# A change to a kernel

A Trainium2 kernel in raw Bass. Each change is traced through the code before it is run; then its result is given, and at the end why.

## The inputs

From the reference program:

~~~python
kernel_name = 'mk_metaformer_d2_conv_nchw128_r2_4f5443'
~~~

The reference program's inputs, by name, type and shape:

~~~text
x: float32 [16, 64, 36, 100]
L0_conv_w_d: float32 [64, 64, 1, 9]
L0_conv_w_u: float32 [64, 64, 1, 9]
L0_conv_w_r: float32 [64, 64, 9, 1]
L0_conv_w_l: float32 [64, 64, 9, 1]
L0_ffn_gate_w: float32 [32, 64]
L0_ffn_gate_b: float32 [32]
L0_ffn_weight1: float32 [32, 65, 256]
L0_ffn_weight2: float32 [32, 257, 64]
L1_conv_w_d: float32 [64, 64, 1, 9]
L1_conv_w_u: float32 [64, 64, 1, 9]
L1_conv_w_r: float32 [64, 64, 9, 1]
L1_conv_w_l: float32 [64, 64, 9, 1]
L1_ffn_W: float32 [64, 64]
L1_ffn_V: float32 [64, 64]
L1_ffn_gamma: float32 [64]
L1_ffn_beta: float32 [64]
~~~

## The kernel

This version passes the check below. Parts that the changes do not touch are left out, as marked.

~~~python
import concourse.bass as bass
from concourse import mybir
from contextlib import ExitStack
B, C, H, W = 16, 64, 36, 100
HB = B // 2
S = H * W
HP, WP = H // 2, W // 2
SLOT = S // 2
HALF = (HB + 1) * SLOT
KT = 9
OFFS = (0, -2, -1, 1, 2)
NO = len(OFFS)
CH_ROWS = 4
CH = CH_ROWS * W
NCH = H // CH_ROWS
RING = 3
LANDED = 2 * 16
E, D1, HID, D2, TOPK = 32, C + 1, 256, 257, 8
NG = 4
TC = 120
NTC = S // TC
EDGE = 2
SPLIT_TAPS = 2 * 2 * NO * 128
SPLIT_LINES = 4 * HB * (WP + 2 * EDGE)
SEG = 30
BODY = 4
FILL_T = 5
FILLS = SEG // FILL_T
EPS_C, EPS_T, EPS_BN = 1e-6, 1e-5, 1e-5
GONE = -3e38
def metaformer(nc, x, conv_w, gate_w, gate_b, weight1, weight2, rnn_w, rnn_v, gamma, beta, out, t_dram, x1_dram, x2_dram):
    fp32, fp32r = mybir.dt.float32, mybir.dt.float32r
    ALU = mybir.AluOpType
    ACT = mybir.ActivationFunctionType
    ds = bass.ds
    with ExitStack() as ctx:
        def sb(name, shape):
            return ctx.enter_context(nc.sbuf_tensor(name, shape, fp32))
        def sem(name):
            return ctx.enter_context(nc.semaphore(name))
        img = sb("img", [128, 2 * HALF])
        with nc.sbuf_tensor("split", [128, SPLIT_TAPS + SPLIT_LINES], fp32r) as split:
            pass
        xl = sb("xl", [128, 2 * S])
        ring = sb("ring", [128, RING * CH])
        sq = sb("sq", [128, 2 * CH])
        sums = sb("sums", [128, RING * CH])
        rparts = ctx.enter_context(nc.sbuf_tensor("rparts", [128, 2 * CH], fp32r))
        rstd = sb("rstd", [128, CH])
        pick = sb("pick", [128, 254])
        spread = ctx.enter_context(nc.sbuf_tensor("spread", [128, 5 * 128], fp32r))
        taps = sb("taps", [128, 4 * NO * 128])
        tt = sums[0:TC, 0:RING * 384]
        tt_pool = sq[:, 0:128]
        pooled_bns = sb("pooled_bns", [128, B * E])
        pooled = pooled_bns[0:D1, :]
        bns = pooled_bns[:, 0:NG * 2 * NCH * 6]
        ident = sb("ident", [128, 128])
        centre = sb("centre", [128, 128])
        average = sq[:, 0:128]
        gate_lhg = sb("gate_lhg", [128, 2 * 128])
        gate = gate_lhg[:, :]
        gbias = sb("gbias", [128, 1])
        top8 = sb("top8", [128, TOPK])
        stat = sb("stat", [128, 8])
        lhg = gate_lhg[:, :]
        graw = sb("graw", [E, C])
        vt = sb("vt", [65, 64])
        wraw_r = sb("wraw_r", [64, 128])
        wbd = sb("wbd", [128, 128])
        gb = sb("gb", [64, 2])
        bnm = sb("bnm", [128, 16])
        fold = sb("fold", [128, 128])
        warm = sb("warm", [1, 1])
        idle = ctx.enter_context(nc.sbuf_tensor("idle", [128, 512], mybir.dt.bfloat16))
        eps = sb("eps", [128, 5])
        ones = sb("ones", [1, B])
        PS = [ctx.enter_context(nc.psum_tensor(f"ps{i}", [128, 512], fp32)) for i in range(8)]
        def half(buf, h):
            return buf[h * 64:(h + 1) * 64]
        wraw = xl[:, 0:2 * C * KT]
        wt = xl[0:64, 2 * C * KT:2 * C * KT + 2 * KT * 128].rearrange("p (a k s o) -> p a k s o", a=2, k=KT, s=2)
        hidden = xl[:, S + 1024:S + 2048]
        outt = xl[0:64, S + 2048:S + 2560]
        yb = xl[0:65, 0:BODY * SEG * B].rearrange("p (s b t) -> p s b t", s=BODY, b=B)
        x2b = xl[0:64, 1920:3840].rearrange("p (b t) -> p b t", b=B)
        ob = xl[0:64, 3840:5760].rearrange("p (b t) -> p b t", b=B)
        wsc = [xl[:, 5760 + h * 64:5824 + h * 64] for h in range(2)]
        wrow = xl[0:64, 5888:5952]
        stage = [xl[:, 5952 + j * SEG * HB:5952 + (j + 1) * SEG * HB].rearrange("p (t b) -> p t b", b=HB) for j in range(2)]
        taps_part = [split[:, p * 2 * NO * 128:(p + 1) * 2 * NO * 128] for p in range(2)]
        def split_line(h, part):
            n = HB * (WP + 2 * EDGE)
            a = SPLIT_TAPS + (2 * h + part) * n
            return split[:, a:a + n].rearrange("p (b j) -> p b j", b=HB)
        def line_pairs(h, part, d=0):
            return split_line(h, part)[:, :, EDGE + d:EDGE + d + WP]
        slots = img[:, :].rearrange("p (z b t) -> p z b t", z=2, b=HB + 1)
        lh = slots[:, 0, 1, 0:2 * NG * 128]
        def w1_at(e):
            if e < 28:
                return slots[0:D1, 0, 1 + 2 * (e // 7), (e % 7) * HID:(e % 7 + 1) * HID]
            b, a = (3, e - 28) if e < 31 else (5, 0)
            return slots[0:D1, 1, b, 16 * C + a * HID:16 * C + (a + 1) * HID]
        def w2_at(c, e):
            return slots[:, 1, 1 + 2 * (2 * c + e // 16), (e % 16) * C:(e % 16 + 1) * C]
        def b2_at(e, n=1):
            if e % 16 < 12:
                b, a = (7, 1)[e // 16], 16 * C + (e % 16) * C
            else:
                b, a = 5, 16 * C + HID + (e // 16) * 4 * C + (e % 16 - 12) * C
            return slots[0:1, 1, b, a:a + n * C]
# ... lines 113 to 142 left out
        top_max, top_found, exp_done, replaced, inverse, kept_top, prob_ready = (
            sem(n) for n in ("top_max", "top_found", "exp_done", "replaced", "inverse", "kept_top", "prob_ready"))
        prob_saved = sem("prob_saved")
        transposed, pool_mm, pool_kept, pool_tr, pool_read = (
            sem(n) for n in ("transposed", "pool_mm", "pool_kept", "pool_tr", "pool_read"))
        tt_ready = [sem(f"tt_ready{j}") for j in range(2)]
        ew_dma, hid_mm, hid_act, eo_mm, outt_ready, lh_zero, lh_tr, lh_ready, lhg_ready = (
            sem(n) for n in ("ew_dma", "hid_mm", "hid_act", "eo_mm", "outt_ready", "lh_zero", "lh_tr", "lh_ready", "lhg_ready"))
        rdma, rnn_t, rnn_w_ready, bn_pe, bn_dve, bn_step, rnn_ready = (
            sem(n) for n in ("rdma", "rnn_t", "rnn_w_ready", "bn_pe", "bn_dve", "bn_step", "rnn_ready"))
        bn_std = sem("bn_std")
        pool_done = sem("pool_done")
        passed = sem("passed")
        step_mm, step_y, seg_done, x2_in, added, out_st = (
            sem(n) for n in ("step_mm", "step_y", "seg_done", "x2_in", "added", "out_st"))
        staged, filled = sem("staged"), sem("filled")
        SPREAD = (PS[4], PS[7])
        STEPS = [H - 1, H - 2, W - 1, W - 2]
        LINES0 = [1, H, 2 * H - 1, 2 * H + W - 2]
        STEPS0 = [0, H - 1, 2 * H - 3, 2 * H + W - 4]
        LINES = 2 * H + 2 * W - 4
        assert LINES == LINES0[3] + STEPS[3]
        def nat(t):
            v = t if len(t.shape) == 3 else t.rearrange("b c h w -> b c (h w)")
            return v.rearrange("(h b) c t -> h c b t", h=2)
        def nat_all(t):
            return t.rearrange("b c t -> c b t")
        def rows_view(p, h):
            return img[p[0]:p[1], h * HALF:(h + 1) * HALF].rearrange("p (b r j) -> p b r j", r=H, j=WP)
        def cols_view(p, h):
            return img[p[0]:p[1], h * HALF:(h + 1) * HALF].rearrange("p (b r j) -> p b r j", r=W, j=HP)
        LOW, HIGH, ALL = (0, 64), (64, 128), (0, 128)
        SIDE = (LOW, HIGH)
        def shape_of(k):
            rows = k < 2
            view, n, pairs = (rows_view, H, WP) if rows else (cols_view, W, HP)
            if k % 2 == 0:
                return view, int(rows), (lambda s: s), (lambda s: s + 1), pairs
            return view, int(rows), (lambda s: s * -1 + (n - 1)), (lambda s: s * -1 + (n - 2)), pairs
        def each_step(eng, k, step):
            n, first = STEPS[k], sum(STEPS[:k])
            with eng.Fori(0, n // 2) as j:
                for u in range(2):
                    step(j * 2 + u, [PS[2 * ((first + u) % 2) + h] for h in range(2)])
            if n % 2:
                step(n - 1, [PS[2 * (first % 2) + h] for h in range(2)])
        SRC = [nat(x), nat(x), nat(t_dram), nat(x1_dram)]
        DST = [None, nat(t_dram), nat(x1_dram), nat(x2_dram)]
        EPS = [EPS_C, EPS_T, EPS_C, EPS_T]
        N2 = 2 * NCH
        def index(u, k):
            g, d, v = u
            return g * N2 + (d * N2 + v * NCH + k)
        def ring_use(u, k):
            g, d, v = u
            return g * (N2 // RING) + (d * N2 + v * NCH + k) // RING
        def units_before(u):
            g, d, v = u
            return g * 2 + (2 * d + v)
        def batch(i, u):
            g, d, v = u
            return g * 2 + (2 * d + v) if i != 2 else g * -2 + (HB - 1 - 2 * d - v)
        SCALE = NCH + 5
        PIECES = 2
        def behind(n, lag, units):
            k, j = n - lag, 0
            while k < 0:
                k, j = k + NCH, j + 1
            return units[j], k, (units + (None,))[j + 1]
# ... lines 212 to 228 left out
        def stat_rows(v, k):
            return 2 * v + k % 2, 2 * (k // 2)
        def token_pieces(k):
            a, b = k * CH, (k + 1) * CH
            if b <= SLOT:
                return [(0, 0, a, CH)]
            if a >= SLOT:
                return [(0, 1, a - SLOT, CH)]
            return [(0, 0, a, SLOT - a), (SLOT - a, 1, 0, b - SLOT)]
        def slot_tokens(z, b, a, m):
            return slots[:, z, ds(b, 1), a:a + m].rearrange("p b t -> p (b t)")
        def whole(b):
            return slots[:, :, ds(b, 1), :].rearrange("p z b t -> p z (b t)")
        spare = slots[:, :, HB, :]
        def own(eng):
            eng.sem_inc(passed, 1)
        NIT = S // (BODY * SEG)
        SLOT_SEGS = SLOT // SEG
        block = ctx.enter_context(nc.Block())
        def sp_norm(sp, i, meanwhile=None):
            st = ln[i]
            def turn(g, final=False):
# ... lines 251 to 253 left out
                def chunk(t, n, h):
                    v, k = n // NCH, n % NCH
                    return t[h, :, ds(at[v], 1), k * CH:(k + 1) * CH].rearrange("c b t -> c (b t)")
                for n in range(N2):
# ... lines 258 to 261 left out
                    else:
                        sp.wait_ge(st.summed, g * N2 + (n + 1))
                        for h in range(2):
                            sp.dma_start(chunk(DST[i], n, h), half(sums, h)[:, r * CH:(r + 1) * CH]).then_inc(st.stored[r], 16)
                    if not final or n + RING < N2:
                        for h in range(2):
# ... lines 268 to 281 left out
        def load_w1(sp, e0, n):
            slot = slots[0:D1, 0, 1 + 2 * (e0 // 7), 0:n * HID] if e0 < 28 else slots[0:D1, 1, 3 if n > 1 else 5, 16 * C:16 * C + n * HID]
            sp.dma_start(slot.rearrange("p (e h) -> p e h", e=n),
                         weight1[e0:e0 + n].rearrange("e d h -> d e h")).then_inc(ew_dma, 16)
        def load_b2(sp, e0, n):
            sp.dma_start(b2_at(e0, n).rearrange("p (e o) -> p e o", e=n),
                         weight2[e0:e0 + n, HID:D2, :].rearrange("e p o -> p e o")).then_inc(ew_dma, 16)
        def load_w2(sp, part):
            c, e0 = part // 2, 16 * (part % 2)
            sp.dma_start(slots[:, 1, 1 + 2 * part, 0:16 * C].rearrange("p (e o) -> p e o", e=16),
                         weight2[e0:e0 + 16, c * 128:(c + 1) * 128, :].rearrange("e p o -> p e o")).then_inc(ew_dma, 16)
# ... lines 293 to 305 left out
        def sp_taps(sp, l):
            for q in range(4):
                sp.dma_start(half(wraw, q % 2)[:, (q // 2) * C * KT:(q // 2 + 1) * C * KT],
                             conv_w[4 * l + q].rearrange("o i a b -> o (i a b)")).then_inc(wdma[l], 16)
        @block.sync
        def _(sp):
            sp.dma_start(graw[:, :], gate_w).then_inc(setup_dma, 16)
            for q in range(4):
                sp.dma_start(gbias[q * E:(q + 1) * E, :], gate_b.rearrange("(e a) -> e a", a=1)).then_inc(setup_dma, 16)
            sp_taps(sp, 0)
            sp.dma_start(wraw_r[:, 0:64], rnn_w).then_inc(rdma, 16)
            sp.dma_start(wraw_r[:, 64:128], rnn_v).then_inc(rdma, 16)
            sp.dma_start(gb[:, 0:1], gamma.rearrange("(e a) -> e a", a=1)).then_inc(rdma, 16)
            sp.dma_start(gb[:, 1:2], beta.rearrange("(e a) -> e a", a=1)).then_inc(rdma, 16)
            sp_norm(sp, 0)
            sp_norm(sp, 1, meanwhile=lambda: early_weights(sp))
            sp.wait_ge(pool_read, NG)
            sp_taps(sp, 1)
            sp_norm(sp, 2)
            sp_norm(sp, 3)
            sp.wait_ge(rnn_ready, 1)
            with sp.Fori(0, NIT) as i:
                sp.dma_start(x2b, nat_all(x2_dram)[:, :, ds(i * (BODY * SEG), BODY * SEG)]).then_inc(x2_in, 16)
                sp.wait_ge(added, i * BODY + 2 * BODY)
                sp.dma_start(nat_all(out.rearrange("b c h w -> b c (h w)"))[:, :, ds(i * (BODY * SEG), BODY * SEG)],
                             ob).then_inc(out_st, 16)
            sp.wait_ge(out_st, 16 * (NIT + 1))
        def stage_segment(pool, j, z, t):
            own(pool)
            pool.tensor_copy(stage[j].rearrange("p t b -> p b t"), slots[:, z, 0:HB, ds(t, SEG)]).then_inc(staged, 1)
        @block.gpsimd
        def _(pool):
            done = [0]
            def alone(ins):
                done[0] += 1
                ins.then_inc(pool_done, 1)
                pool.wait_ge(pool_done, done[0])
            for buf, value in ((ident, 0.0), (average, 0.0), (fold, 0.0), (gate, 0.0), (wbd, 0.0), (taps, 0.0), (ones, 1.0),
                               (pooled, 1.0), (idle, 0.0)):
                alone(pool.memset(buf[:, :], value))
            for n, value in enumerate(EPS + [EPS_BN]):
                alone(pool.memset(eps[:, n:n + 1], value))
            for h in range(2):
                alone(pool.memset(half(average, h)[:, h * 64:(h + 1) * 64], 1.0 / C))
            for base in (0, 64, -64):
                alone(pool.affine_select(out=fold[:, :], in_=fold[:, :], compare_op=ALU.not_equal, fill=0.5, base=base,
                                         pattern=[[-1, 128]], channel_multiplier=1))
            pool.affine_select(out=ident[:, :], in_=ident[:, :], compare_op=ALU.not_equal, fill=1.0, base=0,
                               pattern=[[-1, 128]], channel_multiplier=1).then_inc(consts, 1)
            alone(pool.memset(pick[:, :], 0.0))
            for h in range(2):
                alone(pool.memset(half(pick, h)[:, 126 + h:127 + h], 1.0 / C))
            ones_at = sums[:, 0:5 * 128]
            alone(pool.memset(ones_at, 0.0))
            pool.sem_inc(pick_ready, 1)
            for v in range(2):
                for k in range(NCH):
                    for h in range(2):
                        q, p = stat_rows(v, k)
                        part = ones_at[:, p * 64 + h * 64:p * 64 + (h + 1) * 64]
                        alone(pool.affine_select(out=part, in_=part, compare_op=ALU.not_equal, fill=1.0, base=-(32 * q + p + h),
                                                 pattern=[[0, 64]], channel_multiplier=1))
            pool.tensor_copy(spread[:, :], ones_at).then_inc(spread_ready, 1)
            with pool.Fori(0, NG) as g:
                pool.wait_ge(prob_ready, g * 2 + 2)
                own(pool)
                pool.tensor_copy(whole(2 * g), spare).then_inc(prob_saved, 1)
            pool.wait_ge(eo_mm, 1)
            pool.memset(lh, 0.0).then_inc(lh_zero, 1)
            pool.wait_ge(lh_ready, 1)
            pool.tensor_copy(lhg[:, :], lh[:, (NG - 1) * 256:NG * 256]).then_inc(lhg_ready, 1)
            with pool.Fori(0, NG - 1) as g:
                pool.wait_ge(ln[2].summed, g * N2 + N2)
                own(pool)
                pool.tensor_copy(lhg[:, :], lh[:, ds(g * -256 + (NG - 2) * 256, 256)]).then_inc(lhg_ready, 1)
            pool.wait_ge(rnn_ready, 1)
            for j in range(2):
                stage_segment(pool, j, 0, j * SEG)
            with pool.Fori(0, SLOT_SEGS // 2 - 1) as q:
                for j in range(2):
                    pool.wait_ge(filled, q * 2 + (j + 1))
                    stage_segment(pool, j, 0, q * (2 * SEG) + (j + 2) * SEG)
            with pool.Fori(0, SLOT_SEGS // 2) as q:
                for j in range(2):
                    pool.wait_ge(filled, q * 2 + (SLOT_SEGS - 1 + j))
                    stage_segment(pool, j, 1, q * (2 * SEG) + j * SEG)
            pool.wait_ge(filled, 2 * SLOT_SEGS - 1)
            stage_segment(pool, 0, 0, 0)
        def pe_taps(pe, l):
            pe.wait_ge(wdma[l], 64)
            wk = wraw.rearrange("p (a i k) -> p a k i", a=2, k=KT)
            for a in range(2):
                for k in range(KT):
                    if a == 1 and k % 4 == 0:
                        pe.wait_ge(wcp[l], k // 4 + 1)
                    last = pe.transpose(PS[4 + k // 4][0:64, (k % 4) * 128:(k % 4 + 1) * 128], wk[:, a, k, :], ident[:, :])
                    if k % 4 == 3 or k == KT - 1:
                        last.then_inc(wtr[l], 1)
        def pe_norm(pe, i, before=None, after=None, ending=None):
# ... lines 405 to 449 left out
        def pe_rows(pe, l, k):
            def step(s, banks):
                for h in range(2):
                    acc = banks[h][:, 0:HB * WP].rearrange("p (b j) -> p b j", b=HB)
                    def products(tap_part, line_part):
                        for d in OFFS:
                            t0 = (k * NO + d + 2) * 128
                            ins = pe.matmul(acc, taps_part[tap_part][:, t0:t0 + 128], line_pairs(h, line_part, d),
                                            start=(tap_part == line_part == 0 and d == OFFS[0]),
                                            stop=(line_part == 1 and d == OFFS[-1]))
                        return ins
# ... lines 461 to 466 left out
        def pe_columns(pe, l, k):
            view, s0, src, _, pairs = shape_of(k)
            with pe.Fori(0, STEPS[k]) as s:
                at = pe.snap(src(s))
                for h in range(2):
                    acc = PS[h][:, 0:HB * pairs].rearrange("p (b j) -> p b j", b=HB)
                    v = view(ALL, h)
                    pe.wait_ge(state[l][h], s + LINES0[k])
                    for n, d in enumerate(OFFS):
                        lo, hi = max(0, -d), min(pairs, pairs - d)
                        last = pe.matmul(acc[:, :, lo:hi], taps[:, (k * NO + d + 2) * 128:(k * NO + d + 3) * 128],
                                         v[:, s0:s0 + HB, ds(at, 1), lo + d:hi + d].rearrange("p b r j -> p b (r j)"),
                                         start=(n == 0), stop=(n == NO - 1))
                    last.then_inc(conv[l][h], 1)
        def pe_layer(pe, l):
            pe.wait_ge(taps_lo[l], 1)
            pe_rows(pe, l, 0)
            pe_rows(pe, l, 1)
            pe_columns(pe, l, 2)
            pe_columns(pe, l, 3)
        def logits(pe, u, k, prev):
            g, _, v = u
            if v == 0:
                return
            if k >= 2:
                pe.wait_ge(ln[1].taken, g * NCH + (k - 1))
            pe.wait_ge(ln[1].normed, index(u, k + 1))
            for v in range(2):
                last = pe.matmul(PS[5 + k % 2][:, 0:CH], gate[:, v * 128:(v + 1) * 128],
                                 xl[:, v * S + k * CH:v * S + (k + 1) * CH], start=(v == 0), stop=(v == 1))
            last.then_inc(ln[1].mixed, 1)
        def pooling(pe, g):
            for c in range(NTC + 2):
                if c in (0, NTC // 2):
                    pe.wait_ge(prob_ready, g * 2 + (c // (NTC // 2) + 1))
                    own(pe)
                if c < NTC:
                    bank = PS[5 + c % RING]
                    if c >= RING:
                        pe.wait_ge(tt_ready[(c - RING) % 2], g * (NTC // 2) + ((c - RING) // 2 + 1))
                    pe.transpose(bank[0:TC, 0:128], slots[:, c // (NTC // 2), HB, (c % (NTC // 2)) * TC:(c % (NTC // 2) + 1) * TC], ident[:, :])
                    for v in range(2):
                        last = pe.transpose(bank[0:TC, 128 + v * 128:256 + v * 128],
                                            xl[:, v * S + c * TC:v * S + (c + 1) * TC], ident[:, :])
                    last.then_inc(transposed, 1)
                if c >= 2:
# ... lines 513 to 519 left out
            pe.wait_ge(pool_kept, g + 1)
            own(pe)
            pe.transpose(PS[1][:, 0:128], tt_pool, ident[:, :]).then_inc(pool_tr, 1)
            pe.wait_ge(pool_read, g + 1)
        def mixture(pe, u, k):
            g, d, v = u
            n = v * NCH + k
            if n == 0:
                pe.wait_ge(lhg_ready, g + (d + 1))
            if n >= 2:
                pe.wait_ge(ln[2].summed, index(u, k - 1))
            for o, z, a, m in token_pieces(k):
                last = pe.matmul(PS[5 + n % 2][:, o:o + m], lhg[:, (1 - v) * 128:(2 - v) * 128],
                                 slot_tokens(z, g * -2 + (HB - 2 - 2 * d), a, m), start=True, stop=True)
            last.then_inc(ln[2].mixed, 1)
        def rnn_input(pe, u, k, prev):
            n = u[2] * NCH + k
            if k >= 2 or prev:
                pe.wait_ge(ln[3].taken, index(u, k - 1))
            pe.wait_ge(ln[3].normed, index(u, k + 1))
            for o, z, a, m in token_pieces(k):
                last = pe.matmul(PS[5 + n % 2][:, o:o + m], wbd[:, :], slot_tokens(z, batch(3, u), a, m), start=True, stop=True)
            last.then_inc(ln[3].mixed, 1)
        def fill_input(pe, j, part):
            h, t0 = part // FILLS, part % FILLS * FILL_T
            acc = PS[j][0:64, 0:SEG * B].rearrange("p (t b) -> p t b", b=B)
            for c in range(2):
                last = pe.matmul(acc[c * 32:(c + 1) * 32, t0:t0 + FILL_T, h * HB:(h + 1) * HB], wsc[h][:, c * 32:(c + 1) * 32],
                                 stage[j][:, t0:t0 + FILL_T, :], start=(part == 0), stop=True, skip_group_check=True)
            return last
        def keep_clock(pe, n):
            pe.matmul(PS[2][0:32, 0:n], idle[:, 0:32], idle[:, 0:n], start=True, stop=True)
        @block.tensor
        def _(pe):
            pe.wait_ge(consts, 1)
            pe.wait_ge(setup_dma, 80)
            pe.transpose(PS[7][0:C, 0:E], graw[:, :], ident[0:E, 0:E]).then_inc(gate_t, 1)
            pe.wait_ge(rdma, 64)
            pe.wait_ge(gate_ready, 1)
            for a in range(2):
                last = pe.transpose(PS[7][0:64, 64 + a * 64:128 + a * 64], wraw_r[:, a * 64:(a + 1) * 64], ident[0:64, 0:64])
            last.then_inc(rnn_t, 1)
            pe_taps(pe, 0)
            pe.wait_ge(wcp[0], 6)
            pe.wait_ge(centre_ready, 1)
            pe.wait_ge(pick_ready, 1)
            pe_norm(pe, 0)
# ... lines 567 to 571 left out
            for e in range(E):
                for c in range(2):
                    last = pe.matmul(PS[e // 16][:, (e % 16) * 32 + c * 16:(e % 16) * 32 + (c + 1) * 16],
                                     w1_at(e)[:, c * 128:(c + 1) * 128], pv[:, e, :], start=True, stop=True)
                if e % 16 == 15:
                    last.then_inc(hid_mm, 1)
            pe_taps(pe, 1)
            eo = PS[2][0:64, :].rearrange("p (b e) -> p e b", e=E)
            for e in range(E):
                if e % 16 == 0:
                    pe.wait_ge(hid_act, e // 16 + 1)
                for c in range(2):
                    pe.matmul(eo[:, e, :], w2_at(c, e), hidden[:, e * 32 + c * 16:e * 32 + (c + 1) * 16],
                              start=(c == 0), stop=False)
                last = pe.matmul(eo[:, e, :], b2_at(e), ones[:, 0:B], start=False, stop=True)
            last.then_inc(eo_mm, 1)
            pe.wait_ge(outt_ready, 1)
            for g in range(NG):
                last = pe.transpose(PS[3][:, g * 64:(g + 1) * 64], outt[:, g * 128:(g + 1) * 128], ident[0:64, 0:64])
            last.then_inc(lh_tr, 1)
            pe.wait_ge(wcp[1], 6)
            pe_norm(pe, 2, before=lambda u, k: mixture(pe, u, k))
            pe_layer(pe, 1)
            pe.wait_ge(rnn_w_ready, 1)
            pe_norm(pe, 3, after=lambda *at: rnn_input(pe, *at))
            pe.wait_ge(bn_dve, 1)
            pe.matmul(PS[7][:, 0:1], fold[:, :], bnm[:, 0:1], start=True, stop=True).then_inc(bn_pe, 1)
            pe.wait_ge(bn_dve, 2)
            pe.matmul(PS[7][:, 2:3], fold[:, :], bnm[:, 3:4], start=True, stop=True).then_inc(bn_pe, 1)
            pe.wait_ge(bn_dve, 3)
            pe.transpose(PS[7][0:64, 64:128], wrow, ident[0:64, 0:64])
            pe.transpose(PS[7][0:1, 128:192], bnm[0:64, 8:9], ident[0:64, 0:64]).then_inc(bn_pe, 1)
            pe.wait_ge(rnn_ready, 1)
            pe.wait_ge(staged, 1)
            for part in range(2 * FILLS):
                last = fill_input(pe, 0, part)
            last.then_inc(filled, 1)
            with pe.Fori(0, NIT) as i:
                for s in range(BODY):
                    for t in range(SEG):
                        n = s * SEG + t
                        if n == 0:
                            pe.wait_ge(step_y, BODY * SEG)
                            pe.sem_clear(step_y)
                        else:
                            pe.wait_ge(step_y, n)
                        if t == 0:
                            pe.sem_inc(seg_done, 1)
                        prev = yb[:, s, :, t - 1] if t else yb[:, (s - 1) % BODY, :, SEG - 1]
                        for c in range(2):
                            last = pe.matmul(PS[s % 2][c * 32:(c + 1) * 32, t * B:(t + 1) * B], vt[:, c * 32:(c + 1) * 32],
                                             prev, start=False, stop=True, skip_group_check=True)
                        last.then_inc(step_mm, 1)
                        if t < 2 * FILLS:
                            if t == 0:
                                pe.wait_ge(staged, i * BODY + (s + 2))
                            last = fill_input(pe, (s + 1) % 2, t)
                            if t == 2 * FILLS - 1:
                                last.then_inc(filled, 1)
                            keep_clock(pe, 512)
                        else:
                            keep_clock(pe, 512)
                            keep_clock(pe, 256)
            pe.wait_ge(step_y, BODY * SEG)
            pe.sem_inc(seg_done, 1)
        def split_taps(act, l):
            act.wait_ge(taps_ready[l], 1)
            act.wait_ge(ln[2 * l].normed, NG * N2)
            act.activation(taps_part[0], taps[:, 0:2 * NO * 128], ACT.Copy).then_inc(taps_hi[l], 1)
        def act_relayout(act, l):
            relayout(act, l, 1, lambda o, a: act.activation(o, a, ACT.Copy))
        def relayout(eng, l, h, move):
            eng.wait_ge(state[l][h], LINES0[2] - 1)
            eng.wait_ge(lo[l][h], LINES0[2] - 1)
            eng.sem_inc(relaid[l][h], 1)
            with eng.Fori(0, HB) as b:
                eng.wait_ge(relaid[l][h], b + 1)
                own(eng)
                for hp in range(2):
                    for wp in range(2):
# ... lines 652 to 654 left out
                last.then_inc(relaid[l][h], 1)
            eng.wait_ge(relaid[l][h], HB + 1)
            eng.sem_inc(state[l][h], 1)
        def act_norm(act, i, copy=False, ending=None):
            st = ln[i]
            def natural(u, k):
                r = k % RING
                if k >= RING or u[1] or u[2]:
                    act.wait_ge(st.stored[r], ring_use(u, k) * LANDED)
                    own(act)
                for h in range(2):
                    for hp in range(2):
                        dst = half(sums, h)[:, r * CH:(r + 1) * CH].rearrange("p (r w) -> p r w", w=W)[:, hp::2, :]
                        src = cols_view(SIDE[hp], h)[:, ds(batch(i, u), 1), :, k * (CH_ROWS // 2):(k + 1) * (CH_ROWS // 2)]
                        last = act.activation(dst, src.rearrange("p b w j -> p j (b w)"), ACT.Copy)
                last.then_inc(st.copied, 1)
            def phase(units):
                for n in range(NCH):
# ... lines 673 to 676 left out
                    if u:
# ... lines 678 to 681 left out
                        act.activation(sq[:, j * CH:(j + 1) * CH], PS[k % RING][:, 0:CH], ACT.Square).then_inc(st.squared, 1)
                        act.activation(xl[:, u[2] * S + k * CH:u[2] * S + (k + 1) * CH], PS[k % RING][:, 0:CH], ACT.Copy
                                       ).then_inc(st.kept, 1)
                    u, k, prev = behind(n, 3, units)
                    if u and k == NCH - 1:
                        act.wait_ge(st.var, index(u, NCH))
                        act.activation(half(rstd, u[2]), half(PS[3], u[2])[:, 0:CH], ACT.Sqrt, bias=half(eps, u[2])[:, i:i + 1]
                                       ).then_inc(st.std, 1)
            pipeline(act, i, phase, ending)
        def take_logits(act, g, k):
            act.wait_ge(ln[1].mixed, g * NCH + (k + 1))
            for o, z, a, m in token_pieces(k):
                last = act.activation(spare[:, z, a:a + m], PS[5 + k % 2][:, o:o + m], ACT.Identity, bias=gbias[:, 0:1])
            last.then_inc(ln[1].taken, 1)
        def route(act, g):
# ... lines 697 to 699 left out
            act.wait_ge(top_found, g + 1)
            own(act)
            act.activation(whole(2 * g), spare, ACT.Exp, bias=stat[:, 0:1], accum_out=stat[:, 1:2]).then_inc(exp_done, 1)
            sums_stored(act, g)
            for c in range(1, NTC, 2):
# ... lines 705 to 708 left out
            for v in range(2):
                for h in range(2):
                    last = act.activation(pooled[0:C, ds(g * 128 + (2 * v + h) * E, E)],
                                          half(PS[1], h)[:, v * 64 + h * E:v * 64 + (h + 1) * E], ACT.Copy)
            last.then_inc(pool_read, 1)
            act.wait_ge(prob_saved, g + 1)
            own(act)
        def sums_stored(eng, g):
            for r in range(RING):
                eng.wait_ge(ln[1].stored[r], g * (LANDED * N2 // RING) + LANDED * N2 // RING)
            own(eng)
        def take_transposed(eng, g, c, move):
            eng.wait_ge(transposed, g * NTC + (c + 1))
            if c >= RING:
                eng.wait_ge(pool_mm, g * NTC + (c - RING + 1))
            move(tt[:, (c % RING) * 384:(c % RING + 1) * 384], PS[5 + c % RING][0:TC, 0:384]).then_inc(tt_ready[c % 2], 1)
        @block.scalar
        def _(act):
            act.wait_ge(setup_dma, 80)
            act.wait_ge(consts, 1)
            act.wait_ge(taps_ready[0], 1)
            act_norm(act, 0)
            split_taps(act, 0)
            act_relayout(act, 0)
            for h in range(2):
                act.wait_ge(state[0][h], LINES)
            act_norm(act, 1, copy=True, ending=lambda g: route(act, g))
            for j in range(2):
                act.wait_ge(hid_mm, j + 1)
                act.activation(hidden[:, j * 512:(j + 1) * 512], PS[j][:, :], ACT.Gelu).then_inc(hid_act, 1)
            act.wait_ge(taps_ready[1], 1)
            act_norm(act, 2)
            split_taps(act, 1)
            act_relayout(act, 1)
            for h in range(2):
                act.wait_ge(state[1][h], LINES)
            for r in range(RING):
                act.wait_ge(ln[2].stored[r], LANDED * NG * (N2 // RING))
            act_norm(act, 3, copy=True)
            act.wait_ge(bn_pe, 2)
            act.activation(bnm[0:64, 4:5], PS[7][0:64, 2:3], ACT.Sqrt, bias=eps[0:64, 4:5]).then_inc(bn_std, 1)
            act.wait_ge(rnn_ready, 1)
            act.activation(warm[:, :], ones[0:1, 0:1], ACT.Sigmoid)
            with act.Fori(0, NIT) as i:
                for s in range(BODY):
                    act.wait_ge(added, i * BODY + (s + 1))
                    for t in range(SEG):
                        n = s * SEG + t
                        act.wait_ge(step_mm, n + 1)
                        if n == BODY * SEG - 1:
                            act.sem_clear(step_mm)
                        act.activation(yb[0:64, s, :, t], PS[s % 2][0:64, t * B:(t + 1) * B], ACT.Sigmoid).then_inc(step_y, 1)
        def dve_taps(dve, l):
            for a in range(2):
                for j, (k0, k1) in enumerate(((0, 4), (4, 8), (8, 9))):
                    dve.wait_ge(wtr[l], a * 3 + j + 1)
                    dve.tensor_copy(wt[:, a, k0:k1, :, :],
                                    PS[4 + j][0:64, 0:(k1 - k0) * 128].rearrange("p (k s o) -> p k s o", s=2, o=64)
                                    ).then_inc(wcp[l], 1)
            dve.wait_ge(wcp[l], 6)
            for q in range(4):
                for ip in range(2):
                    for op in range(2):
                        d0, d1 = (-2, 2) if ip == op else (-1, 2) if ip < op else (-2, 1)
                        k0 = 2 * d0 + 4 + ip - op
                        dst = half(taps, ip)[:, q * NO * 128:(q + 1) * NO * 128].rearrange("p (d o c) -> p d o c", d=NO, o=2)
                        last = dve.tensor_copy(dst[:, d0 + 2:d1 + 3, op, :], wt[:, q // 2, k0:k0 + 2 * (d1 - d0) + 1:2, q % 2, :])
            last.then_inc(taps_ready[l], 1)
            dve.wait_ge(taps_ready[l], 1)
        def dve_norm(dve, i, later=None, ending=None):
            st = ln[i]
            def total(u, k):
                r = k % RING
                dve.wait_ge(st.loaded[r], (ring_use(u, k) + 1) * LANDED)
                if i == 2:
                    if k >= RING or u[1] or u[2]:
                        dve.wait_ge(st.stored[r], ring_use(u, k) * LANDED)
                    dve.wait_ge(st.mixed, index(u, k + 1))
                    add = PS[5 + (u[2] * NCH + k) % 2][:, 0:CH]
                else:
                    dve.wait_ge(st.copied, index(u, k + 1))
                    add = sums[:, r * CH:(r + 1) * CH]
                dve.tensor_tensor(sums[:, r * CH:(r + 1) * CH], add, ring[:, r * CH:(r + 1) * CH], ALU.add).then_inc(st.summed, 1)
            def scale(u, k, at):
                c0 = u[2] * S + k * CH
                xc, rs = xl[:, c0:c0 + CH], SPREAD[(u[2] * NCH + k) % 2][:, 0:CH]
                dve.wait_ge(st.spread, index(u, k + 1))
                if i in (0, 2):
                    for h in range(2):
                        for wp in range(2):
                            dst = rows_view(SIDE[wp], h)[:, ds(at, 1), k * CH_ROWS:(k + 1) * CH_ROWS, :]
                            parity = (lambda t: half(t, h).rearrange("p (r j e) -> p r j e", j=WP, e=2)[:, :, :, wp])
                            last = dve.tensor_tensor(dst.rearrange("p b r j -> p (b r) j"), parity(xc), parity(rs), ALU.mult)
                elif i == 1:
# ... lines 803 to 807 left out
            def phase(units):
# ... lines 809 to 812 left out
                for n in range(NCH):
# ... lines 814 to 818 left out
                    if v:
                        w0, w1 = CH * piece // PIECES, CH * (piece + 1) // PIECES
                        done = units_before(v) * PIECES + (piece + 1)
                        r0, high, low = half(rstd, v[2])[:, w0:w1], half(rparts, v[2])[:, w0:w1], half(rparts, v[2])[:, CH + w0:CH + w1]
                        dve.wait_ge(st.std, units_before(v) + 1)
                        dve.reciprocal(r0, r0).then_inc(st.inverse, 1)
# ... lines 825 to 830 left out
                    if v:
                        dve.wait_ge(st.inverse, done)
                        own(dve)
                        dve.tensor_copy(high, r0).then_inc(st.high, 1)
                    u, k, _ = behind(n, SCALE + 3, units)
                    if u and later:
                        later(u, k)
                    if v:
                        dve.wait_ge(st.high, done)
                        own(dve)
                        dve.tensor_tensor(low, r0, high, ALU.subtract).then_inc(st.rstd, 1)
            pipeline(dve, i, phase, ending)
        def dve_route(dve, g):
            dve.wait_ge(ln[1].taken, g * NCH + NCH)
            own(dve)
            dve.max(top8[:, :], spare).then_inc(top_max, 1)
            dve.wait_ge(top_max, g + 1)
# ... lines 848 to 850 left out
            dve.wait_ge(exp_done, g + 1)
            own(dve)
            dve.reciprocal(stat[:, 2:3], stat[:, 1:2]).then_inc(inverse, 1)
            dve.wait_ge(replaced, g + 1)
            own(dve)
            def keep_top(z):
                dve.scalar_tensor_tensor(out=spare[:, z], in0=other[:, z], scalar=GONE / 2, in1=whole(2 * g)[:, z],
                                         op0=ALU.is_lt, op1=ALU.mult).then_inc(kept_top, 1)
            def scale(z):
                dve.wait_ge(kept_top, g * 2 + (z + 1))
                if z == 0:
                    dve.wait_ge(inverse, g + 1)
                own(dve)
                dve.tensor_scalar(spare[:, z], spare[:, z], stat[:, 2:3], None, ALU.mult).then_inc(prob_ready, 1)
            keep_top(0)
# ... lines 866 to 873 left out
        def split_low(dve, l, h, line, after):
            dve.wait_ge(hi[l][h], after)
            dve.wait_ge(state[l][h], after)
            own(dve)
            dve.tensor_tensor(line_pairs(h, 1), line, line_pairs(h, 0), ALU.subtract).then_inc(lo[l][h], 1)
        def dve_rows(dve, l, k):
            target = shape_of(k)[3]
            def step(s, banks):
                at = target(s) if isinstance(s, int) else dve.snap(target(s))
                for h in range(2):
                    acc = banks[h][:, 0:HB * WP].rearrange("p (b j) -> p b j", b=HB)
                    line = rows_view(ALL, h)[:, 1:1 + HB, ds(at, 1), :].rearrange("p b r j -> p b (r j)")
                    dve.wait_ge(conv[l][h], s + (STEPS0[k] + 1))
                    own(dve)
                    dve.scalar_tensor_tensor(out=line_pairs(h, 0), in0=acc, scalar=0.0, in1=line, op0=ALU.max, op1=ALU.add
                                             ).then_inc(hi[l][h], 1)
                    dve.scalar_tensor_tensor(out=line, in0=acc, scalar=0.0, in1=line, op0=ALU.max, op1=ALU.add
                                             ).then_inc(state[l][h], 1)
                    split_low(dve, l, h, line, s + (LINES0[k] + 1))
            each_step(dve, k, step)
        def dve_columns(dve, l, k):
            view, s0, _, target, pairs = shape_of(k)
            with dve.Fori(0, STEPS[k]) as s:
                at = dve.snap(target(s))
                for h in range(2):
                    acc = PS[h][:, 0:HB * pairs].rearrange("p (b j) -> p b j", b=HB)
                    line = view(ALL, h)[:, s0:s0 + HB, ds(at, 1), :].rearrange("p b r j -> p b (r j)")
                    dve.wait_ge(conv[l][h], s + (STEPS0[k] + 1))
                    dve.scalar_tensor_tensor(out=line, in0=acc, scalar=0.0, in1=line, op0=ALU.max, op1=ALU.add
                                             ).then_inc(state[l][h], 1)
        def dve_layer(dve, l):
            dve.wait_ge(ln[2 * l].normed, NG * N2)
            for h in range(2):
                dve.sem_inc(state[l][h], 1)
            for h in range(2):
                for part in range(2):
                    for at in (0, EDGE + WP):
                        dve.tensor_copy(split_line(h, part)[:, :, at:at + EDGE],
                                        pick[:, 0:HB * EDGE].rearrange("p (b j) -> p b j", b=HB))
                line = rows_view(ALL, h)[:, 1:1 + HB, 0, :]
                dve.tensor_copy(line_pairs(h, 0), line).then_inc(hi[l][h], 1)
                split_low(dve, l, h, line, 1)
            dve.wait_ge(taps_hi[l], 1)
            dve.tensor_tensor(taps_part[1], taps[:, 0:2 * NO * 128], taps_part[0], ALU.subtract).then_inc(taps_lo[l], 1)
            dve_rows(dve, l, 0)
            dve_rows(dve, l, 1)
            relayout(dve, l, 0, lambda o, a: dve.tensor_copy(o, a))
            dve_columns(dve, l, 2)
            dve_columns(dve, l, 3)
        def bn_take(dve, u, k):
            g, d, v = u
            dve.wait_ge(ln[3].mixed, index(u, k + 1))
            dve.bn_stats(bns[:, ds(g * (N2 * 6) + (d * N2 + v * NCH + k) * 6, 6)], PS[5 + (v * NCH + k) % 2][:, 0:CH]
                         ).then_inc(ln[3].taken, 1)
        @block.vector
        def _(dve):
            dve.wait_ge(consts, 1)
            dve.tensor_tensor(centre[:, :], ident[:, :], average[:, :], ALU.subtract).then_inc(centre_ready, 1)
            dve.wait_ge(gate_t, 1)
            for v in range(2):
                for h in range(2):
                    c0 = v * 128 + v * 64 + h * E
                    last = dve.tensor_copy(half(gate, h)[:, c0:c0 + E], PS[7][0:C, 0:E])
            last.then_inc(gate_ready, 1)
            dve.wait_ge(rnn_t, 1)
            for h in range(2):
                dve.tensor_copy(half(wbd, h)[:, h * 64:(h + 1) * 64], PS[7][0:64, 64:128])
            dve.tensor_copy(vt[0:64, :], PS[7][0:64, 128:192]).then_inc(rnn_w_ready, 1)
            dve_taps(dve, 0)
            dve_norm(dve, 0)
            dve_layer(dve, 0)
            dve_norm(dve, 1, ending=lambda g: dve_route(dve, g))
            dve_taps(dve, 1)
            dve.wait_ge(eo_mm, 1)
            dve.tensor_copy(outt, PS[2][0:64, :]).then_inc(outt_ready, 1)
            dve.wait_ge(lh_zero, 1)
            dve.wait_ge(lh_tr, 1)
            for g in range(NG):
                for v in range(2):
                    for h in range(2):
                        p, c0 = v * 64 + h * E, (2 * g + v) * 128 + h * 64
                        last = dve.tensor_copy(lh[p:p + E, c0:c0 + 64], PS[3][p:p + E, g * 64:(g + 1) * 64])
            last.then_inc(lh_ready, 1)
            dve_norm(dve, 2)
            dve_layer(dve, 1)
            dve_norm(dve, 3, later=lambda u, k: bn_take(dve, u, k))
            def link(ins, n):
                ins.then_inc(bn_step, 1)
                dve.wait_ge(bn_step, n)
            dve.wait_ge(ln[3].taken, NG * N2)
            dve.bn_aggr(bnm[:, 0:2], bns[:, :]).then_inc(bn_dve, 1)
            dve.wait_ge(bn_pe, 1)
            link(dve.tensor_tensor(bnm[:, 2:3], bnm[:, 0:1], PS[7][:, 0:1], ALU.subtract), 1)
            dve.scalar_tensor_tensor(out=bnm[:, 3:4], in0=bnm[:, 2:3], scalar=bnm[:, 2:3], in1=bnm[:, 1:2],
                                     op0=ALU.mult, op1=ALU.add).then_inc(bn_dve, 1)
            dve.wait_ge(bn_std, 1)
            link(dve.reciprocal(bnm[0:64, 5:6], bnm[0:64, 4:5]), 2)
            link(dve.tensor_tensor(bnm[0:64, 6:7], bnm[0:64, 5:6], gb[:, 0:1], ALU.mult), 3)
            link(dve.tensor_tensor(bnm[0:64, 7:8], PS[7][0:64, 0:1], bnm[0:64, 6:7], ALU.mult), 4)
            link(dve.tensor_tensor(bnm[0:64, 8:9], gb[:, 1:2], bnm[0:64, 7:8], ALU.subtract), 5)
            dve.tensor_scalar(wrow, wraw_r[:, 0:64], bnm[0:64, 6:7], None, ALU.mult).then_inc(bn_dve, 1)
            for h in range(2):
                link(dve.memset(wsc[h], 0.0), 6 + h)
            link(dve.memset(yb[64:65], 1.0), 8)
            dve.memset(yb[0:64, BODY - 1, :, SEG - 1], 0.0).then_inc(step_y, BODY * SEG)
            dve.wait_ge(bn_pe, 3)
            for h in range(2):
                dve.tensor_copy(half(wsc[h], h), PS[7][0:64, 64:128])
            dve.tensor_copy(vt[64:65, :], PS[7][0:1, 128:192]).then_inc(rnn_ready, 1)
            dve.sem_inc(added, BODY)
            dve.sem_inc(out_st, 16)
            with dve.Fori(0, NIT) as i:
                dve.wait_ge(x2_in, i * 16 + 16)
                dve.wait_ge(out_st, i * 16 + 16)
                for s in range(BODY):
                    dve.wait_ge(seg_done, i * BODY + (s + 2))
                    dve.tensor_tensor(ob[:, :, s * SEG:(s + 1) * SEG], x2b[:, :, s * SEG:(s + 1) * SEG], yb[0:64, s, :, :],
                                      ALU.add).then_inc(added, 1)
_INS = ['x', 'L0_conv_w_d', 'L0_conv_w_u', 'L0_conv_w_r', 'L0_conv_w_l', 'L0_ffn_gate_w', 'L0_ffn_gate_b', 'L0_ffn_weight1',
        'L0_ffn_weight2', 'L1_conv_w_d', 'L1_conv_w_u', 'L1_conv_w_r', 'L1_conv_w_l', 'L1_ffn_W', 'L1_ffn_V', 'L1_ffn_gamma',
        'L1_ffn_beta']
_OUTS = [((B, C, H, W), 'float32')]
def kernel(**inputs):
    import numpy as _np
    import concourse.bacc as _bacc
    from concourse import mybir as _mybir
    from concourse.bass_utils import run_bass_kernel_spmd as _run
    nc = _bacc.Bacc("TRN2", target_bir_lowering=False, num_devices=1)
    arrays, a = {}, {}
    for name in _INS:
        v = _np.ascontiguousarray(inputs[name])
        arrays[f"in_{name}_dram"] = v
        a[name] = nc.dram_tensor(f"in_{name}_dram", v.shape, _mybir.dt.from_np(v.dtype), kind="ExternalInput").ap()
    outs = [nc.dram_tensor(f"out_{i}_dram", shape, _mybir.dt.from_np(_np.dtype(dtype)), kind="ExternalOutput").ap()
            for i, (shape, dtype) in enumerate(_OUTS)]
    scratch = [nc.dram_tensor(f"{n}_dram", (B, C, S), _mybir.dt.float32, kind="Internal").ap() for n in ("t", "x1", "x2")]
# ... lines 1010 to 1015 left out
~~~

## The check

Each version is built for the chip and then run in the instruction-level simulator with its race detector on. The run must end, and the outputs must be finite and agree with the reference within bounds. A version can fail by a data race, a semaphore race, a deadlock, NaN or inf, wrong values, a read of memory that it has not written, or a refusal by the build. The simulator fills memory that was never written with NaN and refuses most reads of bytes that still belong to an earlier tile. The race detector takes semaphore waits and drains, with what follows from them, as order. Queue order serves between TensorE's matmuls and transposes, except in the row-tile case below; on another engine it does not order a compute instruction's write after an earlier compute instruction's read, whatever the distance. It also counts as data races, when nothing orders them, two engines on one PSUM bank and 32-partition quadrant, reads included; two matmuls from different row tiles of one tiling mode into one bank and quadrant; and two Pool instructions in which different Q7 cores both read or both write the same 16 partitions, the cores being counted from each operand's start partition. A wait on an engine's compute instruction covers its earlier compute instructions. Most reads of SBUF or PSUM bytes last written under another tensor's name are refused, padding included.

## Change 1, to the kernel above

~~~diff
--- before.py
+++ after.py
@@ -65,7 +65,7 @@
         stat = sb("stat", [128, 8])
         lhg = gate_lhg[:, :]
         graw = sb("graw", [E, C])
-        vt = sb("vt", [65, 64])
+        vt = sb("vt", [64, 64])
         wraw_r = sb("wraw_r", [64, 128])
         wbd = sb("wbd", [128, 128])
         gb = sb("gb", [64, 2])
@@ -82,10 +82,10 @@
         wt = xl[0:64, 2 * C * KT:2 * C * KT + 2 * KT * 128].rearrange("p (a k s o) -> p a k s o", a=2, k=KT, s=2)
         hidden = xl[:, S + 1024:S + 2048]
         outt = xl[0:64, S + 2048:S + 2560]
-        yb = xl[0:65, 0:BODY * SEG * B].rearrange("p (s b t) -> p s b t", s=BODY, b=B)
+        yb = xl[0:64, 0:BODY * SEG * B].rearrange("p (s b t) -> p s b t", s=BODY, b=B)
         x2b = xl[0:64, 1920:3840].rearrange("p (b t) -> p b t", b=B)
         ob = xl[0:64, 3840:5760].rearrange("p (b t) -> p b t", b=B)
-        wsc = [xl[:, 5760 + h * 64:5824 + h * 64] for h in range(2)]
+        wsc = xl[:, 5760:5824]
         wrow = xl[0:64, 5888:5952]
         stage = [xl[:, 5952 + j * SEG * HB:5952 + (j + 1) * SEG * HB].rearrange("p (t b) -> p t b", b=HB) for j in range(2)]
         taps_part = [split[:, p * 2 * NO * 128:(p + 1) * 2 * NO * 128] for p in range(2)]
@@ -155,7 +155,7 @@
         passed = sem("passed")
         step_mm, step_y, seg_done, x2_in, added, out_st = (
             sem(n) for n in ("step_mm", "step_y", "seg_done", "x2_in", "added", "out_st"))
-        staged, filled = sem("staged"), sem("filled")
+        staged, filled, filled_low = sem("staged"), sem("filled"), sem("filled_low")
         SPREAD = (PS[4], PS[7])
         STEPS = [H - 1, H - 2, W - 1, W - 2]
         LINES0 = [1, H, 2 * H - 1, 2 * H + W - 2]
@@ -544,11 +544,11 @@
             h, t0 = part // FILLS, part % FILLS * FILL_T
             acc = PS[j][0:64, 0:SEG * B].rearrange("p (t b) -> p t b", b=B)
             for c in range(2):
-                last = pe.matmul(acc[c * 32:(c + 1) * 32, t0:t0 + FILL_T, h * HB:(h + 1) * HB], wsc[h][:, c * 32:(c + 1) * 32],
-                                 stage[j][:, t0:t0 + FILL_T, :], start=(part == 0), stop=True, skip_group_check=True)
+                last = pe.matmul(acc[c * 32:(c + 1) * 32, t0:t0 + FILL_T, h * HB:(h + 1) * HB], half(wsc, h)[:, c * 32:(c + 1) * 32],
+                                 half(stage[j], h)[:, t0:t0 + FILL_T, :], start=(part == 0), stop=True, skip_group_check=True)
             return last
         def keep_clock(pe, n):
-            pe.matmul(PS[2][0:32, 0:n], idle[:, 0:32], idle[:, 0:n], start=True, stop=True)
+            pe.matmul(PS[2][0:32, 0:n], idle[0:64, 0:32], idle[0:64, 0:n], start=True, stop=True)
         @block.tensor
         def _(pe):
             pe.wait_ge(consts, 1)
@@ -599,12 +599,15 @@
             pe.wait_ge(bn_dve, 2)
             pe.matmul(PS[7][:, 2:3], fold[:, :], bnm[:, 3:4], start=True, stop=True).then_inc(bn_pe, 1)
             pe.wait_ge(bn_dve, 3)
-            pe.transpose(PS[7][0:64, 64:128], wrow, ident[0:64, 0:64])
-            pe.transpose(PS[7][0:1, 128:192], bnm[0:64, 8:9], ident[0:64, 0:64]).then_inc(bn_pe, 1)
+            pe.transpose(PS[7][0:64, 64:128], wrow, ident[0:64, 0:64]).then_inc(bn_pe, 1)
             pe.wait_ge(rnn_ready, 1)
             pe.wait_ge(staged, 1)
             for part in range(2 * FILLS):
+                if part == FILLS:
+                    pe.wait_ge(filled_low, 1)
                 last = fill_input(pe, 0, part)
+                if part == FILLS - 1:
+                    last.then_inc(filled_low, 1)
             last.then_inc(filled, 1)
             with pe.Fori(0, NIT) as i:
                 for s in range(BODY):
@@ -757,7 +760,8 @@
                         act.wait_ge(step_mm, n + 1)
                         if n == BODY * SEG - 1:
                             act.sem_clear(step_mm)
-                        act.activation(yb[0:64, s, :, t], PS[s % 2][0:64, t * B:(t + 1) * B], ACT.Sigmoid).then_inc(step_y, 1)
+                        act.activation(yb[:, s, :, t], PS[s % 2][0:64, t * B:(t + 1) * B], ACT.Sigmoid,
+                                       bias=bnm[0:64, 8:9]).then_inc(step_y, 1)
         def dve_taps(dve, l):
             for a in range(2):
                 for j, (k0, k1) in enumerate(((0, 4), (4, 8), (8, 9))):
@@ -938,7 +942,7 @@
             dve.wait_ge(rnn_t, 1)
             for h in range(2):
                 dve.tensor_copy(half(wbd, h)[:, h * 64:(h + 1) * 64], PS[7][0:64, 64:128])
-            dve.tensor_copy(vt[0:64, :], PS[7][0:64, 128:192]).then_inc(rnn_w_ready, 1)
+            dve.tensor_copy(vt[:, :], PS[7][0:64, 128:192]).then_inc(rnn_w_ready, 1)
             dve_taps(dve, 0)
             dve_norm(dve, 0)
             dve_layer(dve, 0)
@@ -972,14 +976,11 @@
             link(dve.tensor_tensor(bnm[0:64, 7:8], PS[7][0:64, 0:1], bnm[0:64, 6:7], ALU.mult), 4)
             link(dve.tensor_tensor(bnm[0:64, 8:9], gb[:, 1:2], bnm[0:64, 7:8], ALU.subtract), 5)
             dve.tensor_scalar(wrow, wraw_r[:, 0:64], bnm[0:64, 6:7], None, ALU.mult).then_inc(bn_dve, 1)
-            for h in range(2):
-                link(dve.memset(wsc[h], 0.0), 6 + h)
-            link(dve.memset(yb[64:65], 1.0), 8)
-            dve.memset(yb[0:64, BODY - 1, :, SEG - 1], 0.0).then_inc(step_y, BODY * SEG)
+            dve.memset(yb[:, BODY - 1, :, SEG - 1], 0.0).then_inc(step_y, BODY * SEG)
             dve.wait_ge(bn_pe, 3)
             for h in range(2):
-                dve.tensor_copy(half(wsc[h], h), PS[7][0:64, 64:128])
-            dve.tensor_copy(vt[64:65, :], PS[7][0:1, 128:192]).then_inc(rnn_ready, 1)
+                last = dve.tensor_copy(half(wsc, h), PS[7][0:64, 64:128])
+            last.then_inc(rnn_ready, 1)
             dve.sem_inc(added, BODY)
             dve.sem_inc(out_st, 16)
             with dve.Fori(0, NIT) as i:
@@ -987,7 +988,7 @@
                 dve.wait_ge(out_st, i * 16 + 16)
                 for s in range(BODY):
                     dve.wait_ge(seg_done, i * BODY + (s + 2))
-                    dve.tensor_tensor(ob[:, :, s * SEG:(s + 1) * SEG], x2b[:, :, s * SEG:(s + 1) * SEG], yb[0:64, s, :, :],
+                    dve.tensor_tensor(ob[:, :, s * SEG:(s + 1) * SEG], x2b[:, :, s * SEG:(s + 1) * SEG], yb[:, s, :, :],
                                       ALU.add).then_inc(added, 1)
 _INS = ['x', 'L0_conv_w_d', 'L0_conv_w_u', 'L0_conv_w_r', 'L0_conv_w_l', 'L0_ffn_gate_w', 'L0_ffn_gate_b', 'L0_ffn_weight1',
         'L0_ffn_weight2', 'L1_conv_w_d', 'L1_conv_w_u', 'L1_conv_w_r', 'L1_conv_w_l', 'L1_ffn_W', 'L1_ffn_V', 'L1_ffn_gamma',
~~~

### Trace

1. The diff, in order.
- `vt` shrinks from [65, 64] to [64, 64].
- `yb` covers partitions 0:64 only. `wsc` becomes one view, `xl[:, 5760:5824]`.
- New semaphore `filled_low`.
- `fill_input`: both operands become `half(wsc, h)` and `half(stage[j], h)`, so K falls from 128 to 64. Output `PS[j][0:64]` is unchanged.
- `keep_clock`: `idle[0:64]`, K = 64, bank PS[2].
- The PE loses the transpose of `bnm[0:64, 8:9]`. The `wrow` transpose now carries `bn_pe`.
- The first fill of bank 0 gets an increment of `filled_low` after part 5 and a wait before part 6.
- The sigmoid takes `bias=bnm[0:64, 8:9]` and writes `yb[:, s, :, t]`.
- DVE: the copy into `vt` is now whole. Three linked memsets and the copy into `vt[64:65]` go away, and `rnn_ready` sits on the second copy into `wsc`. The final add reads `yb[:, s, :, :]`.

2. Are the values the same? The old recurrent product had K = 65, with a row of ones times `vt[64]`, the transpose of `bnm[:, 8]`. The new one has K = 64, and the bias enters in the activation. The Trainium skill's ScalarE page gives `func(scale * in + bias)`, so sigmoid(acc + bias) is the same function. The old `wsc[h]` was zero outside its half. The new operand drops those zero rows, and `half(stage[j], h)` keeps the matching 64 partitions. Values agree.

3. Is the bias ready? `bnm[:, 8:9]` is written by link 5, and DVE waits `bn_step` 5. `rnn_ready` comes later on DVE, and ACT has `act.wait_ge(rnn_ready, 1)` before the loop. The operand is [64, 1] in SBUF on the output's partitions, which is legal. Closed.

4. `bn_pe` counts: the two fold matmuls give 1 and 2, and the `wrow` transpose gives 3. DVE waits 3 before it reads `PS[7][0:64, 64:128]`. The PE starts that transpose after `bn_dve` 3, which DVE reaches after its PS[7] read in link 4. ACT's read of PS[7] precedes `bn_std`, which DVE awaited. No bank conflict there.

5. Removed memsets: does any byte stay unwritten? `wsc` is 128 partitions by 64 columns. `half(wsc, 0)` and `half(wsc, 1)` both receive a full 64 by 64 copy, so all is written. `bn_step` is waited only inside `link`, the last being 5, so nothing waits for 6, 7 or 8. `yb` partition 64 is no longer read, because `prev` comes from the 64-partition view. The previous use of `xl` by DVE is covered by its wait on `ln[3].taken`, NG * N2; the norm lines are partly left out. `rnn_ready` on the last DVE copy covers the earlier copy and the `step_y` memset.

6. `step_y`: the memset adds BODY * SEG = 120. The PE waits 120, clears, then waits 1, 2, and so on. This is unchanged and still holds.

7. Row tiles are new here. With K = 64, h = 0 operands start at partition 0 and h = 1 operands at partition 64. Each matmul has M = 32, so the two are different row tiles of one 64-row mode. Both write PS[j] quadrants 0 and 1. The Trainium skill's PSUM page says that different row tiles may not access one PSUM bank at the same time and that software must synchronise them. Queue order is not enough for this pair.

8. First fill, bank 0. Parts 0 to 5 have h = 0 and parts 6 to 11 have h = 1. Part 5's second matmul increments `filled_low`, and part 6 is preceded by `pe.wait_ge(filled_low, 1)`. The c = 0 matmul of part 5 and all before it are earlier PE instructions, so the wait covers them. This crossing closes.

9. Next crossing: out of the first fill into the loop. Part 11 reads partitions 64:128 and writes PS[0], with its increment on `filled`. Then at i = 0, s = 0, t = 0 the PE does `pe.wait_ge(step_y, BODY * SEG)`. Who gave those 120? The DVE memset of `yb`, which precedes `rnn_ready` and therefore all the fills. The wait is already met and says nothing about parts 6 to 11. `sem_clear(step_y)` and `sem_inc(seg_done, 1)` wait for no matmul either.
The recurrent matmul follows: `vt[:, 0:32]` with `prev` from partitions 0:64, row tile 0, into `PS[0][0:32, 0:16]`, then the same for c = 1 on 32:64. Part 6 wrote columns t = 0..4, batches 8..15 of that same bank from row tile 64, and the recurrent product accumulates onto them.

10. Could another chain order them? `filled` is waited only by the Pool, before it stages again. The PE's `pe.wait_ge(staged, i * BODY + (s + 2))` comes after the t = 0 recurrent matmul and asks for only 2, which the two opening `stage_segment` calls supply. The `staged` 1 wait came before the fills. No other PE wait lies between. So parts 6 to 11 and recurrent step 0 are unordered across row tiles, in one bank and both quadrants. In the old code this was a 128-row fill and a 65-row product, both starting at partition 0, hence one row tile.

11. Inside the loop, at s = 0: at t = 5 the order is recurrent matmul with `step_mm` 6, then `fill_input` part 5 (row tile 0, PS[1]), then `keep_clock`. At t = 6 the PE waits `step_y` 6. ACT gives that after `step_mm` 6, the recurrent matmul issued before fill 5. Hence fills 0 to 4 are covered and fill 5 is not. Fill 6 (row tile 64) then writes PS[1] with no wait on fill 5. This is a second unordered pair, repeated in each segment.

12. A middle trip elsewhere: fill 11 at t = 11 precedes recurrent t = 12, whose `step_mm` leads to the `step_y` 13 wait. The next segment's recurrence into that bank starts after t = 29, so that crossing is ordered. `keep_clock` uses row tile 0 in PS[2] only, with no partner from row tile 64. Only the two places above stay open.

13. Weighing. Bias, counts and removed memsets hold, and values would be right in issue order. The first fault met is the pair of step 9: the upper-half fills of bank 0 against the first recurrent matmul. Step 11 repeats the fault in the loop. Both follow from the code on every schedule, since no semaphore links them. The forecast is a data race on a PSUM bank between row tiles.

Verdict before the run: it fails with a data race (chance of passing: 7 in 100).

### Result

The version failed with a data race.

~~~text
PsumBankConflict: PSUM bank conflict (core 0): PE WRITE(ps0) and the earlier PE WRITE(ps0) both use PSUM bank 0, partitions 0-31, and nothing orders them: the earlier instruction is PE instruction #10297 and engine PE is only synchronized with PE instructions through #10286. PSUM collision: two Tensor Engine matmuls from different row tiles (stationary operands at SBUF partitions 64 and 0, tiling mode 64x32) write the same PSUM bank quadrant (partitions 0-31 and 0-31) without ordering. The PE array runs different row tiles of one tiling mode concurrently; on trn2 this is NRT error 1004 (PSUM_COLLISION) at 4 or more fp32 columns per matmul and silently wrong sums at 1-2 columns.
Prior Instruction I-4898 :  PE Matmult out=[dt.float32@ps0_set+408:[[512, 32], [16, 5], [1, 8]]] in=[dt.float32@xl_set+466952:[[7200, 64], [1, 40]], dt.float32@xl_set+466560:[[7200, 64], [1, 32]]] start_tensor_calc=False stop_tensor_calc=True tile_size=(64, 32) tile_position=(64, 0) 
Current Instruction I-4908 :  PE Matmult out=[dt.float32@ps0_set:[[512, 32], [1, 16]]] in=[dt.float32@xl_set+1469:[[7200, 64], [30, 16]], dt.float32@vt_set:[[64, 64], [1, 32]]] start_tensor_calc=False stop_tensor_calc=True tile_size=(64, 32) tile_position=(0, 0) 
Prior Instruction Traceback:
  File
~~~

## Trying a fix

Step 9 found this. Offset 408 is 25 * 16 + 8, so prior #10297 is part 11's c = 0 fill from partition 64; the current write is the recurrent product from partition 0. PE is synchronized through #10286, part 5's last matmul. Step 11's in-loop pair needs its own wait.

~~~diff
--- before.py
+++ after.py
@@ -610,4 +610,5 @@
                     last.then_inc(filled_low, 1)
             last.then_inc(filled, 1)
+            pe.wait_ge(filled, 1)
             with pe.Fori(0, NIT) as i:
                 for s in range(BODY):
@@ -629,5 +630,9 @@
                             if t == 0:
                                 pe.wait_ge(staged, i * BODY + (s + 2))
+                            if t == FILLS:
+                                pe.wait_ge(filled_low, i * BODY + (s + 2))
                             last = fill_input(pe, (s + 1) % 2, t)
+                            if t == FILLS - 1:
+                                last.then_inc(filled_low, 1)
                             if t == 2 * FILLS - 1:
                                 last.then_inc(filled, 1)
~~~

Waiting for filled 1 completes every opening fill before the recurrent product. In the loop, filled_low starts at 1 and gains one per segment, so i * BODY + (s + 2) names exactly the fill issued one step earlier. Both increments precede their waits on the PE, so neither can deadlock, and later increments follow the waits. Fill 11 is covered by step_y 13. The remaining risk is a fault hidden in the removed DVE work or the bias. Chance of passing: 91 in 100.

The patched version passed the check.

The pass confirms that the message's fault is gone with both hunks in place and that no hidden fault stopped the check; the patched version was not run on a chip. The patch cures the fault: it orders the two row-tile switches that steps 9 and 11 left open. No run tested the loop hunk alone. "Fill 11 is covered by step_y 13" holds for `s = 0`; in general the count is `s * SEG + 13`.

## Why change 1 failed

The rule is the message's, and the Trainium skill's PSUM page agrees: different row tiles of one tiling mode may not write one bank and quadrant without ordering. Before the change the fill used 128 rows and the product 65, each from partition 0, so queue order served. A chip could meet the fault too: that page reports error 1004 at four or more columns, and these matmuls write 40 and 16 (not run).

The trace in hindsight. The forecast of the trace was right. Step 9 decided it: the wait at t = 0 was "already met and says nothing about parts 6 to 11". Step 10 closed the `staged` route correctly, since 2 comes from the two opening stagings.

Step 11's second fault, part 5 against part 6 inside the loop, was not reached by the failing run. The printed waits support it: `step_y` 6 follows `step_mm` 6, issued before fill 5. The patched version adds a `filled_low` wait exactly there. Step 5 leaned in part on left-out norm lines and said so.

To carry over. When a change cuts the contraction rows so that matmuls of one tiling mode into one PSUM bank and quadrant start at different SBUF partitions, list every switch between row tiles there, the entry into the loop included. Find for each an explicit drain of the PE, or a wait, before the later tile's first matmul, that depends on the completion of the earlier tile's last matmul or of a PE matmul or transpose issued after it.
